# Storage type of the packed edge records (`split`, `rec`, `split_records`) and the views through which the engines reach them

A Trainium2 kernel in raw Bass, reviewed for correctness before it was run.

## The reference

~~~python
import numpy as np
import jax
import jax.numpy as jnp
def _softmax(x, axis=-1):
    return jax.nn.softmax(x, axis=axis)
def _gelu(x):
    return jax.nn.gelu(x, approximate=True)
def _silu(x):
    return jax.nn.silu(x)
def _sigmoid(x):
    return jax.nn.sigmoid(x)
def _layernorm(x, axis=-1, eps=1e-05):
    m = jnp.mean(x, axis=axis, keepdims=True)
    v = jnp.var(x, axis=axis, keepdims=True)
    return (x - m) / jnp.sqrt(v + eps)
def _scatter_add(tgt, idx, src, axis=0):
    return tgt.at[idx].add(src)
def _segment_sum(src, seg, n):
    return jax.ops.segment_sum(src, seg, n)
kernel_name = 'mk_gnn_resnorm_d1_gnn_r32_cc0365'
def setup_inputs(seed: int=0):
    np.random.seed(seed)
    _w = jnp.asarray
    def _rec_inputs():
        import jax
        import jax.numpy as jnp
        _gk = jax.random.key(seed)
        x = -0.0004402 + 1 * jax.random.normal(jax.random.fold_in(_gk, 1), (3125, 16), jnp.float32)
        src = jax.random.randint(jax.random.fold_in(_gk, 2), (100000,), 0, 3125, jnp.int32)
        dst = jax.random.randint(jax.random.fold_in(_gk, 3), (100000,), 0, 3125, jnp.int32)
        _o = jnp.argsort(dst, stable=True)
        src = src[_o]
        dst = dst[_o]
        edge_attr_16 = -3.57403e-05 + 0.999761 * jax.random.normal(jax.random.fold_in(_gk, 12), (100000, 16), jnp.float32)
        return (x, src, dst, edge_attr_16)
    x, src, dst, edge_attr_16 = _rec_inputs()
    def _L0_gnn_setup():
        import jax, jax.numpy as jnp
        import numpy as np
        N_NODES = 30000
        N_EDGES = 9375
        IN_FEATS = 16
        OUT_FEATS = 16
        EDGE_DIM = 16
        key = jax.random.key(seed)
        ks = jax.random.split(key, 8)
        feat = jax.random.normal(ks[0], (N_NODES, IN_FEATS), dtype=jnp.float32)
        efeat = jax.random.normal(ks[1], (N_EDGES, EDGE_DIM), dtype=jnp.float32)
        W_msg = jax.random.normal(ks[2], (EDGE_DIM, IN_FEATS * OUT_FEATS), dtype=jnp.float32) * 0.1
        b_msg = jnp.zeros((IN_FEATS * OUT_FEATS,), dtype=jnp.float32)
        W_attn = jax.random.normal(ks[3], (EDGE_DIM, IN_FEATS * OUT_FEATS), dtype=jnp.float32) * 0.1
        b_attn = jnp.zeros((IN_FEATS * OUT_FEATS,), dtype=jnp.float32)
        src = jax.random.randint(ks[4], (N_EDGES,), 0, N_NODES, dtype=jnp.int32)
        dst = jax.random.randint(ks[5], (N_EDGES,), 0, N_NODES, dtype=jnp.int32)
        return {'feat': feat, 'efeat': efeat, 'W_msg': W_msg, 'b_msg': b_msg, 'W_attn': W_attn, 'b_attn': b_attn, 'src': src, 'dst': dst}
    _L0_gnn_all = _L0_gnn_setup()
    _L0_gnn_in = {k: v for k, v in _L0_gnn_all.items() if k in ('W_msg', 'b_msg', 'W_attn', 'b_attn')}
    del _L0_gnn_all
    return {'x': x, 'src': src, 'dst': dst, 'edge_attr_16': edge_attr_16, 'L0_gnn_W_msg': _L0_gnn_in['W_msg'], 'L0_gnn_b_msg': _L0_gnn_in['b_msg'], 'L0_gnn_W_attn': _L0_gnn_in['W_attn'], 'L0_gnn_b_attn': _L0_gnn_in['b_attn']}
def reference(x, src, dst, edge_attr_16, L0_gnn_W_msg, L0_gnn_b_msg, L0_gnn_W_attn, L0_gnn_b_attn):
    import jax
    import jax.numpy as jnp
    def _L0_gnn_ref(feat, efeat, W_msg, b_msg, W_attn, b_attn, src, dst):
        import jax, jax.numpy as jnp
        import numpy as np
        N_NODES = 30000
        N_EDGES = 9375
        IN_FEATS = 16
        OUT_FEATS = 16
        EDGE_DIM = 16
        N, in_f = feat.shape
        E = efeat.shape[0]
        w_m = (efeat @ W_msg + b_msg).reshape(E, in_f, -1)
        w_a = (efeat @ W_attn + b_attn).reshape(E, in_f, -1)
        h_src = feat[src][:, :, None]
        e1 = w_m * h_src
        e2 = w_a * h_src
        seg_max = jax.ops.segment_max(e2, dst, num_segments=N)
        ex = jnp.exp(e2 - seg_max[dst])
        denom = jax.ops.segment_sum(ex, dst, num_segments=N)
        attn = ex / denom[dst]
        ft = jax.ops.segment_sum(e1 * attn, dst, num_segments=N)
        return ft.sum(axis=1)
    x = _layernorm(x + _L0_gnn_ref(x, edge_attr_16, L0_gnn_W_msg, L0_gnn_b_msg, L0_gnn_W_attn, L0_gnn_b_attn, src, dst), axis=-1)
    return x
_drawn_inputs = setup_inputs
def setup_inputs(seed=0):
    import zlib
    import numpy as np
    out = dict(_drawn_inputs(seed))
    spreads = {'L0_gnn_b_msg': (0.0, 0.1), 'L0_gnn_b_attn': (0.0, 0.1)}
    factors = {}
    for name, (base, spread) in spreads.items():
        noise = np.random.default_rng([zlib.crc32(name.encode()), seed]).standard_normal(out[name].shape)
        drawn = base * np.exp(spread * noise) if base else spread * noise
        out[name] = jnp.asarray(drawn.astype(out[name].dtype))
    for name, factor in factors.items():
        out[name] = (out[name] * factor).astype(out[name].dtype)
    return out
~~~

## The kernel before

This version produced NaN or inf:

~~~text
NonfiniteError: split has 54 nan elements, 0.03935401119402985%
~~~

Parts that the change does not touch are left out, as marked.

~~~python
from contextlib import ExitStack
import concourse.bass as bass
from concourse import mybir
F32 = mybir.dt.float32
BF16 = mybir.dt.bfloat16
I16 = mybir.dt.int16
I32 = mybir.dt.int32
ALU = mybir.AluOpType
ACT = mybir.ActivationFunctionType
AX = mybir.AxisListType
P = 128
NUM_NODES = 3125
NUM_EDGES = 100000
FEAT = 16
ATT = FEAT * FEAT
BOTH = 2 * ATT
SLOTS = 4
GROUPS = 2
SIDE = SLOTS * GROUPS
NUM_BLOCKS = NUM_EDGES // SLOTS
TILES = -(-(NUM_BLOCKS + NUM_NODES) // (GROUPS * P))
CHUNKS = TILES * GROUPS * P
WIDE = GROUPS * P
RECORDS = 4 * TILES
NODE_COLS = 25
NODE_P = NUM_NODES // NODE_COLS
NUM_SEGS = 250
SEG = NUM_EDGES // NUM_SEGS
KROWS = 6 * FEAT + 4
PARTS = SLOTS * KROWS
DST_AT = PARTS
H_AT = PARTS + 2 * SLOTS
REC = H_AT + 2 * SLOTS * FEAT
PREP_EDGES = 8
PREP_ROWS = NUM_EDGES // PREP_EDGES
PREPS = -(-PREP_ROWS // P)
PREP_RING = 5
PREP_FIRST = 6
LEAD = PREP_FIRST + 4
NEG = -2.0 ** 99
CUT = -2.0 ** 125
SKIP = 60000.0
EPS = 1e-5
RING = 4
OUT_RING = 3
def gnn_kernel(nc, feat_d, src_d, dst_d, seg_rows_d, seg_last_d, x_d, w_d, b_d, out_d):
    chunk_d = nc.dram_tensor("chunk_table", [CHUNKS, 3], F32, kind="Internal").ap()
    split_d = nc.dram_tensor("split_records", [NUM_BLOCKS, REC], BF16, kind="Internal").ap()
    recmax_d = nc.dram_tensor("record_maxima", [RECORDS, ATT], F32, kind="Internal").ap()
    mask_d = nc.dram_tensor("mask_table", [TILES, 3 * WIDE], BF16, kind="Internal").ap()
    rectab_d = nc.dram_tensor("record_table", [4, RECORDS], F32, kind="Internal").ap()
    recidx_d = nc.dram_tensor("record_index", [RECORDS], I32, kind="Internal").ap()
    sums_d = nc.dram_tensor("sums", [CHUNKS, BOTH], F32, kind="Internal").ap()
    with ExitStack() as ctx:
        def sb(name, shape, dt=F32):
            return ctx.enter_context(nc.sbuf_tensor(name, shape, dt))
        def ps(name, shape, dt=F32):
            return ctx.enter_context(nc.psum_tensor(name, shape, dt))
        def sem(name):
            return ctx.enter_context(nc.semaphore(name))
        row_iota = sb("row_iota", [P, P])
        part_iota = sb("part_iota", [P, 1])
        node_iota = sb("node_iota", [P, NODE_COLS + 1])
        chunk_iota = sb("chunk_iota", [TILES, WIDE])
        place_iota = sb("place_iota", [TILES, GROUPS, P])
        ident = sb("ident", [P, P])
        ident16 = sb("ident16", [P, P], BF16)
        before = sb("before", [P, P])
        zeros = sb("zeros", [P, 6 * P])
        ones16 = sb("ones16", [P, FEAT])
        minus_part = sb("minus_part", [P, 1])
        one_col = sb("one_col", [P, 1])
        eps = sb("eps", [P, 1])
# ... lines 74 to 76 left out
        w_neg = sb("w_neg", [1, BOTH], BF16)
        w_rows = sb("w_rows", [KROWS, BOTH], BF16)
        COLS = NODE_COLS + 1
        seg_last = sb("seg_last", [P, NUM_SEGS], I32)
        seg_f = sb("seg_f", [P, COLS])
        seg_i = sb("seg_i", [P, COLS], I32)
        start = sb("start", [P, COLS])
        start_i = sb("start_i", [P, COLS], I32)
        end_i = sb("end_i", [P, COLS], I32)
        blk0 = sb("blk0", [P, COLS])
        blk1 = sb("blk1", [P, COLS])
# ... lines 88 to 91 left out
        chunk0 = sb("chunk0", [P, NODE_COLS])
        chunk0_i = sb("chunk0_i", [P, NODE_COLS], I32)
        entry = sb("entry", [P, NODE_COLS, 3])
        has_edges = sb("has_edges", [P, NODE_COLS])
        table = sb("table", [TILES, WIDE, 3])
        filled = sb("filled", [TILES, 3, WIDE])
        tile_ends = sb("tile_ends", [3, TILES + 1])
        tile_carry = sb("tile_carry", [TILES, 3])
        c_node = sb("c_node", [TILES, WIDE])
        c_off = sb("c_off", [TILES, WIDE])
        c_blk = sb("c_blk", [TILES, WIDE])
        c_begin = sb("c_begin", [TILES, WIDE])
        c_group = sb("c_group", [TILES, WIDE])
        c_at = sb("c_at", [TILES, WIDE])
        c_negrow = sb("c_negrow", [TILES, WIDE])
        c_a = sb("c_a", [TILES, WIDE])
        c_b = sb("c_b", [TILES, WIDE])
        c_mask = sb("c_mask", [TILES, 3 * WIDE], BF16)
        c_rec = sb("c_rec", [TILES, 4, 4])
        t_node = sb("t_node", [P, 2 * TILES])
        t_blk = sb("t_blk", [P, 2 * TILES], I32)
        t_negrow = sb("t_negrow", [P, 2 * TILES])
        edge_feat = sb("edge_feat", [P, PREP_RING, PREP_EDGES * FEAT])
        edge_src = sb("edge_src", [P, PREP_RING, PREP_EDGES], I32)
        in_rest = sb("in_rest", [P, PREP_RING, PREP_EDGES, FEAT])
        split = sb("split", [P, PREP_RING, 2, REC], BF16)
        rec = sb("rec", [P, RING, GROUPS, REC], BF16)
        partsT = sb("partsT", [KROWS, 2, SIDE * P], BF16)
        em = sb("em", [P, RING, SIDE, FEAT, 2, FEAT])
        max4 = sb("max4", [P, 4, FEAT, FEAT])
        chunk_max = sb("chunk_max", [P, 2, GROUPS * ATT])
        mask = sb("mask", [P, 2, 3 * WIDE], BF16)
        fwd_max = sb("fwd_max", [P, 2 * WIDE])
        chunk_fwd = sb("chunk_fwd", [P, GROUPS * ATT])
        end_onehot = sb("end_onehot", [P, 2, WIDE])
        off_diag = sb("off_diag", [P, WIDE])
        node_max = sb("node_max", [P, 2, GROUPS * ATT])
        row_onehot = sb("row_onehot", [P, RING, GROUPS, P])
        off_row = sb("off_row", [P, GROUPS, P])
        sum_rows = sb("sum_rows", [P, OUT_RING, GROUPS, BOTH])
        rec_max = sb("rec_max", [TILES, 4, ATT])
        rec_node = sb("rec_node", [P, RECORDS])
        rec_target = sb("rec_target", [1, RECORDS])
        rec_from = sb("rec_from", [TILES, 4])
        rec_from_i = sb("rec_from_i", [TILES, 4], I32)
        rec_flag = sb("rec_flag", [TILES, 4])
        rec_idx = sb("rec_idx", [TILES, 4], I32)
        rec_idxrow = sb("rec_idxrow", [1, RECORDS], I32)
        r_masks = sb("r_masks", [P, 3, RECORDS])
        r_weight = sb("r_weight", [P, 2, RECORDS])
        r_shift = sb("r_shift", [P, 2, RECORDS])
        x_rows = sb("x_rows", [P, NODE_COLS * FEAT])
# ... lines 144 to 151 left out
        em_flat = em[:, :, :, :, :, :].rearrange("p r s i m o -> p (r s i m o)")
        sub_rows = em_flat[:, 0:COLS * SEG].bitcast(I32).rearrange("p (c e) -> p c e", c=COLS)
        less_at = COLS * SEG
        seg_less = em_flat[:, 0:COLS * NUM_SEGS].rearrange("p (c e) -> p c e", c=COLS)
        sub_less = em_flat[:, less_at:less_at + 2 * SEG].rearrange("p (u e) -> p u e", u=2)
        def region(at, k, width):
            return em_flat[:, at:at + k * width].rearrange("p (k r) -> p k r", k=k)
        r_rows = region(0, 4, BOTH)
        r_grouped = region(4 * BOTH, 4, BOTH)
# ... lines 161 to 189 left out
        w_placed = sem("w_placed")
        in_landed = [sem(f"in_landed{u}") for u in range(PREP_RING)]
        in_part1 = sem("in_part1")
        in_rest1 = sem("in_rest1")
        in_part2 = sem("in_part2")
        in_rest2 = sem("in_rest2")
        in_part3 = sem("in_part3")
        h_landed = [sem(f"h_landed{u}") for u in range(PREP_RING)]
        split_stored = [sem(f"split_stored{u}") for u in range(PREP_RING)]
        rec_landed = [sem(f"rec_landed{u}") for u in range(RING)]
        inv_ready = sem("inv_ready")
        h_fixed = sem("h_fixed")
# ... lines 202 to 242 left out
        out_stored = sem("out_stored")
        block = ctx.enter_context(nc.Block())
        def bc(ap, axis, shape):
            return ap.unsqueeze(axis).to_broadcast(shape)
        FIRST, LAST = -4, TILES + 2
        def tile(t):
            return 0 <= t < TILES
        def prep(q):
            return 0 <= q < PREPS
        def prep_rows(q):
            return min(P, PREP_ROWS - q * P)
        def since(eng, s, count):
            if count > 0:
                eng.wait_ge(s, count)
        def rounds(t, ring):
            return 16 * (t // ring + 1)
        @block.sync
        def _(sp):
            def load_prep(q):
                if not prep(q):
                    return
                u, n = q % PREP_RING, prep_rows(q)
                since(sp, split_stored[u], 16 * (q // PREP_RING))
                sp.dma_start(edge_feat[0:n, u, :], feat_d[q * P:q * P + n, :]).then_inc(in_landed[u], 16)
                sp.dma_start(edge_src[0:n, u, :], src_d[q * P:q * P + n, :]).then_inc(in_landed[u], 16)
                sp.dma_start(split[0:n, u, :, DST_AT:H_AT].bitcast(I32),
                             dst_d[q * P:q * P + n, :].rearrange("p (b s) -> p b s", b=2)
                             ).then_inc(in_landed[u], 16)
            def store_prep(q):
                if not prep(q):
                    return
                u, n = q % PREP_RING, prep_rows(q)
                sp.wait_ge(in_landed[u], 48 * (q // PREP_RING + 1))
                sp.wait_ge(in_part3, q + 1)
                sp.wait_ge(h_landed[u], PREP_EDGES * rounds(q, PREP_RING))
                sp.dma_start(split_d[2 * q * P:2 * (q * P + n), :].rearrange("(p b) w -> p (b w)", b=2),
                             split[0:n, u, :, :].rearrange("p b w -> p (b w)")).then_inc(split_stored[u], 16)
            sp.dma_start(seg_last[:, :], seg_last_d.partition_broadcast(P)).then_inc(loads, 16)
            load_prep(0)
            sp.dma_start(w_all[0:16, :], w_d).then_inc(loads, 16)
            sp.dma_start(w_all[16:17, :], b_d).then_inc(loads, 16)
            for q in range(1, PREP_RING):
                load_prep(q)
            sp.wait_ge(consts, 1)
            sp.dma_start(chunk_d.rearrange("(t j) c -> t (j c)", t=TILES), zeros[0:TILES, :]).then_inc(zeroed, 16)
            sp.wait_ge(w_split, 1)
            for k, part in enumerate([0, 1, 2, 0, 1, 0]):
                sp.dma_start(w_rows[16 * k:16 * k + 16, :], w_part[0:16, part, :]).then_inc(w_placed, 16)
            for part in range(3):
                sp.dma_start(w_rows[96 + part:97 + part, :], w_part[16:17, part, :]).then_inc(w_placed, 16)
            sp.dma_start(w_rows[99:100, :], w_neg[:, :]).then_inc(w_placed, 16)
            sp.dma_start(x_rows[0:NODE_P, :], x_d.rearrange("(p r) f -> p (r f)", p=NODE_P)).then_inc(x_landed, 16)
            store_prep(0)
            load_prep(5)
# ... lines 297 to 313 left out
            def store_maxima(t):
                if tile(t):
                    sp.wait_ge(max_copied, t + 1)
                    for e in range(2):
                        at = e * (P - 1)
                        sp.dma_start(recmax_d[4 * t:4 * t + 4, :].rearrange("(g e) k -> e g k", e=2)[e:e + 1, :, :],
                                     node_max[at:at + 1, t % 2, :].rearrange("p (g k) -> p g k", g=GROUPS)
                                     ).then_inc(recmax_stored[t % 2], 16)
            def store_sums(t):
# ... lines 323 to 346 left out
                sp.dma_start(rec_max[:, a, :], recmax_d[a * TILES:(a + 1) * TILES, :]).then_inc(recmax_landed, 16)
            sp.wait_ge(recidx_stored, 16)
            with nc.allow_non_contiguous_dma(reason="440 indices"):
                sp.dma_start(rec_idx[:, :], recidx_d.rearrange("(a t) -> t a", a=4)).then_inc(recidx_landed, 16)
            sp.wait_ge(f_out, 1)
            sp.dma_start(out_d.rearrange("(p r) f -> p (r f)", p=NODE_P), out_rows[0:NODE_P, :]).then_inc(out_stored, 16)
            sp.wait_ge(out_stored, 16)
        @block.gpsimd
        def _(pool):
            def iota(out, pattern, mult):
                nc.gpsimd.iota(out, pattern, base=0, channel_multiplier=mult,
                               allow_small_or_imprecise_dtypes=True).then_inc(iotas, 1)
            iota(row_iota[:, :], [[1, P]], 0)
            iota(part_iota[:, :], [[0, 1]], 1)
            iota(node_iota[:, :], [[1, COLS]], NODE_COLS)
            iota(chunk_iota[:, :], [[1, WIDE]], WIDE)
            iota(place_iota[:, :, :], [[0, GROUPS], [1, P]], 0)
            def gather(out, src, idx):
                return nc.gpsimd.indirect_dma_start(out, None, src, bass.IndirectOffsetOnAxis(idx, 0))
            def gather_features(q):
                if not prep(q):
                    return
                u, n = q % PREP_RING, prep_rows(q)
                pool.wait_ge(in_landed[u], 48 * (q // PREP_RING + 1))
                for e in range(PREP_EDGES):
                    at = H_AT + 2 * FEAT * (e % SLOTS)
                    gather(split[0:n, u, e // SLOTS, at:at + 2 * FEAT].bitcast(F32), x_d,
                           edge_src[0:n, u, e:e + 1]).then_inc(h_landed[u], 16)
            gather_features(0)
            pool.wait_ge(seg_ready, 1)
            for j in range(COLS):
                gather(sub_rows[:, j, :], seg_rows_d, seg_i[:, j:j + 1]).then_inc(sub_landed[j // 4], 16)
            gather_features(1)
            pool.wait_ge(entry_ready, 1)
            pool.wait_ge(zeroed, 16)
            for j in range(NODE_COLS):
                n = NODE_P + 1 if j == 0 else NODE_P
                nc.gpsimd.indirect_dma_start(chunk_d, bass.IndirectOffsetOnAxis(chunk0_i[0:n, j:j + 1], 0),
                                             entry[0:n, j, :], None).then_inc(entry_stored, 16)
            for q in range(2, PREP_FIRST):
                gather_features(q)
            pool.wait_ge(chunk_cols, 6)
            def gather_records(t):
                if not tile(t):
                    return
                v = t % RING
                q = min(t, PREPS - 1)
                pool.wait_ge(split_stored[q % PREP_RING], rounds(q, PREP_RING))
                since(pool, times_h, 4 * (t - RING + 1))
                since(pool, t_ready, t - RING + 1)
                for g in range(GROUPS):
                    col = GROUPS * t + g
                    gather(rec[:, v, g, :], split_d, t_blk[:, col:col + 1]).then_inc(rec_landed[v], 16)
            for t in range(FIRST, LAST + 1):
                gather_records(t + 4)
                gather_features(t + LEAD)
            for u in range(OUT_RING):
                since(pool, rows_stored[u], 16 * ((TILES - 1 - u) // OUT_RING + 1))
            pool.wait_ge(from_ready, 1)
            for a in range(4):
                gather(r_rows[0:TILES, a, :], sums_d, rec_from_i[:, a:a + 1]).then_inc(r_loaded, 16)
            last_row = pool.to_reg(CHUNKS - 1)
            pool.wait_ge(recidx_landed, 16)
            pool.wait_ge(r_placed, 4)
            for a in range(4):
                nc.gpsimd.indirect_dma_start(sums_d, bass.IndirectOffsetOnAxis(rec_idx[:, a:a + 1], 0),
                                             r_back[0:TILES, a, :], None,
                                             bounds_check=last_row, oob_is_err=False).then_inc(r_stored, 16)
            pool.wait_ge(r_stored, 64)
            for j in range(NODE_COLS):
                gather(fin[0:NODE_P, j, :], sums_d, chunk0_i[0:NODE_P, j:j + 1]).then_inc(f_loaded[j // 5], 16)
        @block.scalar
        def _(act):
            act.wait_ge(consts, 1)
            def place(q, n, lo, copies):
                u = q % PREP_RING
                at = split[0:n, u, :, 0:PARTS].rearrange("p b (s k) -> p b s k", s=SLOTS)
                return at[:, :, :, lo:lo + FEAT * copies].rearrange("p b s (d k) -> p (b s) d k", d=copies)
            def part1(q):
                if not prep(q):
                    return
                u, n = q % PREP_RING, prep_rows(q)
                act.wait_ge(in_landed[u], 48 * (q // PREP_RING + 1))
                x = edge_feat[0:n, u, :].rearrange("p (e k) -> p e k", k=FEAT)
                nc.scalar.copy(split_part(q, n, 0, 3), bc(x, 2, [n, PREP_EDGES, 3, FEAT])).then_inc(in_part1, 1)
            def split_part(q, n, lo, copies):
                u = q % PREP_RING
                whole = split[0:n, u, :, 0:PARTS].rearrange("p b (s k) -> p b s k", s=SLOTS)
                return whole[:, :, :, lo:lo + FEAT * copies].rearrange("p b s (d k) -> p b s d k", d=copies)
            def part2(q):
                if not prep(q):
                    return
                u, n = q % PREP_RING, prep_rows(q)
                act.wait_ge(in_rest1, q + 1)
                nc.scalar.copy(split_part(q, n, 48, 2),
                               bc(in_rest[0:n, u, :, :], 2, [n, PREP_EDGES, 2, FEAT])).then_inc(in_part2, 1)
            def part3(q):
                if not prep(q):
                    return
                u, n = q % PREP_RING, prep_rows(q)
                act.wait_ge(in_rest2, q + 1)
                nc.scalar.copy(split_part(q, n, 80, 1),
                               in_rest[0:n, u, :, :].unsqueeze(2)).then_inc(in_part3, 1)
            for q in range(PREP_FIRST):
                part1(q)
                part2(q - 1)
                part3(q - 2)
            act.wait_ge(chunk_cols, 6)
            def row_places(t):
                if not tile(t):
                    return
                since(act, sums_ready, 2 * (t - RING + 1))
                for g in range(GROUPS):
                    col = GROUPS * t + g
                    nc.scalar.activation(off_row[:, g, :], row_iota[:, :], ACT.Abs,
                                         bias=t_negrow[:, col:col + 1]).then_inc(row_off, 1)
                for g in range(GROUPS):
                    act.wait_ge(row_off, 2 * t + g + 1)
                    nc.scalar.activation(row_onehot[:, t % RING, g, :], off_row[:, g, :], ACT.Relu,
                                         bias=one_col[:, 0:1], scale=-1.0).then_inc(onehot_ready, 1)
            def end_places(t):
# ... lines 468 to 477 left out
            def exponents(t):
                if not tile(t):
                    return
                act.wait_ge(shifted, t + 1)
                e = em[:, t % RING, :, :, 0, :]
                nc.scalar.activation(e, e, ACT.Exp).then_inc(exp_done, 1)
            def copy_parts(t):
# ... lines 485 to 487 left out
                since(act, prod_ready, 4 * (t - 1))
                nc.scalar.copy(partsT[:, t % 2, :], bank_t[0:KROWS, :]).then_inc(t_copied, 1)
            def copy_forward(t):
                if not tile(t):
# ... lines 492 to 536 left out
        def _(pe):
# ... lines 538 to 562 left out
                if not tile(t):
                    return
                pe.wait_ge(fwd_done, t + 1)
                for a in range(2):
                    for g in range(GROUPS):
                        mm = nc.tensor.transpose(bank_max[:, g * ATT + a * P:g * ATT + (a + 1) * P],
                                                 fwd_max[:, a * WIDE + g * P:a * WIDE + (g + 1) * P], ident[:, :])
                mm.then_inc(fwd_back, 1)
            def pick_ends(t):
                if not tile(t):
                    return
                pe.wait_ge(fwd_copied, t + 1)
                pe.wait_ge(end_ready, t + 1)
                for g in range(GROUPS):
                    mm = nc.tensor.matmul(bank_max[:, g * ATT:(g + 1) * ATT], end_onehot[:, t % 2, g * P:(g + 1) * P],
                                          chunk_fwd[:, g * ATT:(g + 1) * ATT], start=True, stop=True)
                mm.then_inc(max_back, 1)
            def turn_parts(t):
                if not tile(t):
                    return
                pe.wait_ge(inv_ready, t + 1)
                since(pe, t_copied, t)
                for k in range(SIDE):
                    s, g = k // GROUPS, k % GROUPS
                    mm = nc.tensor.transpose(bank_t[0:KROWS, k * P:(k + 1) * P],
                                             rec[:, t % RING, g, s * KROWS:(s + 1) * KROWS], ident16[:, :])
                mm.then_inc(t_ready, 1)
            def products(t, j):
                if not tile(t):
                    return
                if j == 0:
                    pe.wait_ge(t_copied, t + 1)
                since(pe, times_h, 4 * t + j - 1)
                for g in range(GROUPS):
                    k = GROUPS * j + g
                    mm = nc.tensor.matmul(bank_prod[j % 2][:, g, :], partsT[:, t % 2, k * P:(k + 1) * P],
                                          w_rows[:, :], start=True, stop=True)
                mm.then_inc(prod_ready, 1)
            def sum_slots(t, g, slots):
                if not tile(t):
                    return
                if slots[0] == 0:
                    pe.wait_ge(weighted, 2 * (t + 1))
                    pe.wait_ge(onehot_ready, 2 * (t + 1))
                    since(pe, sums_copied, 2 * t - 1 + g)
                for s in slots:
                    mm = nc.tensor.matmul(bank_sum[g][:, :], row_onehot[:, t % RING, g, :],
                                          em[:, t % RING, s * GROUPS + g, :, :, :].rearrange("p i m o -> p (i m o)"),
                                          start=(s == 0), stop=(s == SLOTS - 1))
                if slots[-1] == SLOTS - 1:
                    mm.then_inc(sums_ready, 1)
            for t in range(FIRST, LAST + 1):
# ... lines 615 to 634 left out
            for m in range(2):
                for a in range(2):
                    k = 2 * m + a
                    for c in range(4):
                        nc.tensor.transpose(bank_prod[m][:, a, c * TILES:(c + 1) * TILES],
                                            r_grouped[0:TILES, c, k * P:(k + 1) * P],
                                            ident[0:TILES, 0:TILES]).then_inc(r_t, 1)
            pe.wait_ge(r_total, 1)
            for c in range(4):
                for k in range(4):
                    nc.tensor.transpose(bank_prod[c // 2][0:TILES, c % 2, k * P:(k + 1) * P],
                                        r_acc[:, k, c * TILES:(c + 1) * TILES], ident[:, :]).then_inc(r_turned, 1)
        @block.vector
        def _(v_eng):
            count = [0]
            def link(ins):
                count[0] += 1
                ins.then_inc(dve, 1)
                v_eng.wait_ge(dve, count[0])
            V = nc.vector
            def rest1(q):
                if not prep(q):
                    return
                u, n = q % PREP_RING, prep_rows(q)
                v_eng.wait_ge(in_part1, q + 1)
                first = split[0:n, u, :, 0:PARTS].rearrange("p b (s k) -> p b s k", s=SLOTS)[:, :, :, 0:FEAT]
                V.tensor_tensor(in_rest[0:n, u, :, :].rearrange("p (b s) k -> p b s k", b=2),
                                edge_feat[0:n, u, :].rearrange("p (b s k) -> p b s k", b=2, s=SLOTS), first,
                                ALU.subtract).then_inc(in_rest1, 1)
            def rest2(q):
                if not prep(q):
                    return
                u, n = q % PREP_RING, prep_rows(q)
                v_eng.wait_ge(in_part2, q + 1)
                second = split[0:n, u, :, 0:PARTS].rearrange("p b (s k) -> p b s k", s=SLOTS)[:, :, :, 48:48 + FEAT]
                r = in_rest[0:n, u, :, :].rearrange("p (b s) k -> p b s k", b=2)
                V.tensor_tensor(r, r, second, ALU.subtract).then_inc(in_rest2, 1)
            for u in range(PREP_RING):
                link(V.memset(split[:, u, :, 0:PARTS].rearrange("p b (s k) -> p b s k", s=SLOTS)[:, :, :, 96:100], 1.0))
            link(V.memset(one_col[:, :], 1.0))
            link(V.memset(eps[:, :], EPS))
            link(V.memset(ones16[:, :], 1.0))
            link(V.memset(w_neg[:, :], 0.0))
            link(V.memset(w_neg[:, :].rearrange("p (i m o) -> p i m o", m=2, o=FEAT)[:, :, 0, :], NEG))
            v_eng.wait_ge(iotas, 5)
            link(V.tensor_scalar(minus_part[:, :], part_iota[:, :], -1.0, None, ALU.mult))
            V.memset(zeros[:, :], 0.0).then_inc(consts, 1)
            v_eng.wait_ge(consts, 1)
            v_eng.wait_ge(loads, 48)
            link(V.tensor_tensor(seg_less[:, :, :], bc(seg_last[:, :], 1, [P, COLS, NUM_SEGS]),
                                 bc(node_iota[:, :], 2, [P, COLS, NUM_SEGS]), ALU.is_lt))
            link(V.tensor_reduce(tmp[:, :], seg_less[:, :, :], AX.X, ALU.add))
            link(V.tensor_scalar(seg_f[:, :], tmp[:, :], float(NUM_SEGS - 1), None, ALU.min))
            V.tensor_copy(seg_i[:, :], seg_f[:, :]).then_inc(seg_ready, 1)
            link(V.tensor_scalar(before[:, :], row_iota[:, :], part_iota[:, 0:1], None, ALU.is_gt))
            link(V.tensor_scalar(ident[:, :], row_iota[:, :], part_iota[:, 0:1], None, ALU.is_equal))
            link(V.tensor_scalar(ident16[:, :], row_iota[:, :], part_iota[:, 0:1], None, ALU.is_equal))
            link(V.tensor_copy(w_part[:, 0, :], w_all[:, :]))
            link(V.tensor_tensor(w_rest[:, :], w_all[:, :], w_part[:, 0, :], ALU.subtract))
            link(V.tensor_copy(w_part[:, 1, :], w_rest[:, :]))
            link(V.tensor_tensor(w_rest[:, :], w_rest[:, :], w_part[:, 1, :], ALU.subtract))
            V.tensor_copy(w_part[:, 2, :], w_rest[:, :]).then_inc(w_split, 1)
            for q in range(PREP_RING):
                rest1(q)
                rest2(q - 1)
# ... lines 700 to 747 left out
            link(V.tensor_tensor(c_blk[:, :], chunk_iota[:, :], c_off[:, :], ALU.subtract))
            link(V.tensor_scalar(c_blk[:, :], c_blk[:, :], float(NUM_BLOCKS - 1), None, ALU.min))
            link(V.tensor_tensor(c_at[:, :], c_begin[:, :], c_group[:, :], ALU.max))
            link(V.tensor_tensor(c_negrow[:, :], c_group[:, :], c_at[:, :], ALU.subtract))
            link(V.tensor_tensor(c_a[:, 1:WIDE], c_node[:, 1:WIDE], c_node[:, 0:WIDE - 1], ALU.not_equal))
            for g in range(GROUPS):
                lo, hi = g * P, (g + 1) * P
                for a in range(2):
                    link(V.tensor_scalar(c_mask[:, a * WIDE + lo + 1:a * WIDE + hi], c_a[:, lo + 1:hi], CUT, None, ALU.mult))
                link(V.memset(c_b[:, hi - 1:hi], float(P - 1)))
                link(V.tensor_scalar(c_b[:, lo:hi - 1], c_a[:, lo + 1:hi], 1.0, -float(P), ALU.subtract, ALU.mult))
                link(V.tensor_tensor(c_b[:, lo:hi - 1], c_b[:, lo:hi - 1], row_iota[0:TILES, 0:P - 1], ALU.add))
                back = slice(hi - 1, lo - 1 if lo else None, -1)
                link(V.tensor_tensor_scan(c_off[:, back], zeros[0:TILES, 0:P], c_b[:, back], float(P), ALU.add, ALU.min))
            V.tensor_copy(c_mask[:, 2 * WIDE:3 * WIDE], c_off[:, :]).then_inc(chunk_ready, 1)
            for k, cols_of in enumerate([t_node, t_blk, t_negrow]):
                for g in range(GROUPS):
                    v_eng.wait_ge(chunk_ps, 2 * k + g + 1)
                    V.tensor_copy(cols_of[:, g:2 * TILES:2], bank_sum[g][:, k * P:k * P + TILES]).then_inc(chunk_cols, 1)
            v_eng.wait_ge(chunk_cols, 6)
            def ends(ap):
                return ap.rearrange("t (g j) -> t g j", g=GROUPS)[:, :, 0:P:P - 1]
            def records_of(k):
                return c_rec[:, k, :].rearrange("t (g e) -> t g e", g=GROUPS)
            link(V.tensor_copy(records_of(0), ends(c_node[:, :])))
            link(V.tensor_copy(records_of(1), ends(c_begin[:, :])))
            link(V.tensor_copy(records_of(2), ends(c_at[:, :])))
            link(V.memset(c_rec[:, 3, :], 1.0))
            V.tensor_scalar(records_of(3)[:, :, 1], ends(c_negrow[:, :])[:, :, 1], 0.0, None,
                            ALU.is_lt).then_inc(chunk_ready, 1)
            v_eng.wait_ge(chunk_ready, 2)
            def invalid_slots(t):
                if not tile(t):
                    return
                v = t % RING
                v_eng.wait_ge(rec_landed[v], 2 * rounds(t, RING))
                dst = rec[:, v, :, DST_AT:H_AT].bitcast(I32)
                flags = rec[:, v, :, KROWS - 1:PARTS:KROWS]
                V.tensor_tensor(flags, dst, bc(t_node[:, GROUPS * t:GROUPS * (t + 1)], 2, [P, GROUPS, SLOTS]),
                                ALU.not_equal).then_inc(inv_ready, 1)
            def fix_features(t):
                if not tile(t):
                    return
                v = t % RING
                v_eng.wait_ge(inv_ready, t + 1)
                flags = rec[:, v, :, KROWS - 1:PARTS:KROWS].bitcast(I16)
                for g in range(GROUPS):
                    V.copy_predicated(rec[:, v, g, H_AT:REC].bitcast(F32).rearrange("p (s k) -> p s k", s=SLOTS),
                                      bc(flags[:, g, :], 2, [P, SLOTS, FEAT]),
                                      bc(ones16[:, :], 1, [P, SLOTS, FEAT])).then_inc(h_fixed, 1)
            def times_features(t, j):
                if not tile(t):
                    return
                v = t % RING
                if j == 0:
                    v_eng.wait_ge(h_fixed, 2 * (t + 1))
                    since(v_eng, sums_ready, 2 * (t - RING + 1))
                v_eng.wait_ge(prod_ready, 4 * t + j + 1)
                h = rec[:, v, :, H_AT + 2 * FEAT * j:H_AT + 2 * FEAT * (j + 1)].bitcast(F32)
                V.tensor_tensor(em[:, v, 2 * j:2 * j + 2, :, :, :].rearrange("p s i m o -> p s i (m o)"),
                                bank_prod[j % 2][:, :, :].rearrange("p s (i x) -> p s i x", i=FEAT),
                                bc(h, 3, [P, GROUPS, FEAT, 2 * FEAT]), ALU.mult).then_inc(times_h, 1)
            def run_forward(t):
                if not tile(t):
                    return
                v_eng.wait_ge(mask_landed[t % 2], rounds(t, 2))
                v_eng.wait_ge(maxT_ready, t + 1)
                since(v_eng, fwd_back, t)
                V.tensor_tensor_scan(fwd_max[:, :], mask[:, t % 2, 0:2 * WIDE], bank_max[:, :], CUT, ALU.add,
                                     ALU.max).then_inc(fwd_done, 1)
            def weigh(t, half):
                if not tile(t):
                    return
                v_eng.wait_ge(exp_done, t + 1)
                m = em[:, t % RING, 4 * half:4 * half + 4, :, 1, :]
                V.tensor_tensor(m, m, em[:, t % RING, 4 * half:4 * half + 4, :, 0, :], ALU.mult).then_inc(weighted, 1)
            def max_slots(t):
                if not tile(t):
                    return
                v = t % RING
                v_eng.wait_ge(times_h, 4 * (t + 1))
                V.tensor_tensor(max4[:, :, :, :], em[:, v, 0:4, :, 0, :], em[:, v, 4:8, :, 0, :],
                                ALU.max).then_inc(max_half, 1)
            def max_chunks(t):
# ... lines 832 to 838 left out
            def shift(t):
                if not tile(t):
                    return
                v_eng.wait_ge(max_copied, t + 1)
                e = em[:, t % RING, :, :, 0, :].rearrange("p (s g) i o -> p s (g i) o", g=GROUPS)
                m = node_max[:, t % 2, :].rearrange("p (x o) -> p x o", o=FEAT)
                V.tensor_tensor(e, e, bc(m, 1, [P, SLOTS, GROUPS * FEAT, FEAT]), ALU.subtract).then_inc(shifted, 1)
            for t in range(FIRST, LAST + 1):
                q = t + LEAD
# ... lines 848 to 924 left out
def kernel(x, src, dst, edge_attr_16, L0_gnn_W_msg, L0_gnn_b_msg, L0_gnn_W_attn, L0_gnn_b_attn):
    import numpy as np
    import concourse.bacc as bacc
    from concourse.bass_utils import run_bass_kernel_spmd
    src, dst = np.asarray(src), np.asarray(dst)
    w = np.stack([np.asarray(L0_gnn_W_attn).reshape(FEAT, FEAT, FEAT),
                  np.asarray(L0_gnn_W_msg).reshape(FEAT, FEAT, FEAT)], axis=2).reshape(FEAT, BOTH)
    b = np.stack([np.asarray(L0_gnn_b_attn).reshape(FEAT, FEAT),
                  np.asarray(L0_gnn_b_msg).reshape(FEAT, FEAT)], axis=1).reshape(1, BOTH)
    arrays = {
        "features": np.asarray(edge_attr_16).reshape(PREP_ROWS, PREP_EDGES * FEAT),
        "src": src.reshape(PREP_ROWS, PREP_EDGES),
        "dst": dst.reshape(PREP_ROWS, PREP_EDGES),
        "dst_segments": dst.reshape(NUM_SEGS, SEG),
        "dst_seg_last": np.ascontiguousarray(dst[SEG - 1::SEG]),
        "x": np.asarray(x),
        "w": w,
# ... lines 942 to 944 left out
    args = [nc.dram_tensor(f"in_{k}", a.shape, mybir.dt.from_np(a.dtype), kind="ExternalInput").ap()
            for k, a in arrays.items()]
    out = nc.dram_tensor("out_0", (NUM_NODES, FEAT), F32, kind="ExternalOutput").ap()
# ... lines 948 to 951 left out
~~~

## The change

Each block of four edges travels as one packed record: bf16 feature parts, int32 destinations and fp32 source features. The change declares the record as int32 words in SBUF and DRAM, so that stores and gathers move plain words instead of reading fp32 bit patterns as bf16. The feature parts are reached through bf16 views `split16` and `rec16`, the invalid flags through `rec16_bits`, and the source features through fp32 views. Offsets are restated in words, and the record keeps its byte layout.

~~~diff
--- before.py
+++ after.py
@@ -27,11 +27,11 @@
 NUM_SEGS = 250
 SEG = NUM_EDGES // NUM_SEGS
 KROWS = 6 * FEAT + 4
 PARTS = SLOTS * KROWS
-DST_AT = PARTS
-H_AT = PARTS + 2 * SLOTS
-REC = H_AT + 2 * SLOTS * FEAT
+DST_AT = PARTS // 2
+H_AT = DST_AT + SLOTS
+WORDS = H_AT + SLOTS * FEAT
 PREP_EDGES = 8
 PREP_ROWS = NUM_EDGES // PREP_EDGES
 PREPS = -(-PREP_ROWS // P)
 PREP_RING = 5
@@ -44,9 +44,9 @@
 RING = 4
 OUT_RING = 3
 def gnn_kernel(nc, feat_d, src_d, dst_d, seg_rows_d, seg_last_d, x_d, w_d, b_d, out_d):
     chunk_d = nc.dram_tensor("chunk_table", [CHUNKS, 3], F32, kind="Internal").ap()
-    split_d = nc.dram_tensor("split_records", [NUM_BLOCKS, REC], BF16, kind="Internal").ap()
+    split_d = nc.dram_tensor("split_records", [NUM_BLOCKS, WORDS], I32, kind="Internal").ap()
     recmax_d = nc.dram_tensor("record_maxima", [RECORDS, ATT], F32, kind="Internal").ap()
     mask_d = nc.dram_tensor("mask_table", [TILES, 3 * WIDE], BF16, kind="Internal").ap()
     rectab_d = nc.dram_tensor("record_table", [4, RECORDS], F32, kind="Internal").ap()
     recidx_d = nc.dram_tensor("record_index", [RECORDS], I32, kind="Internal").ap()
@@ -113,10 +113,13 @@
         t_negrow = sb("t_negrow", [P, 2 * TILES])
         edge_feat = sb("edge_feat", [P, PREP_RING, PREP_EDGES * FEAT])
         edge_src = sb("edge_src", [P, PREP_RING, PREP_EDGES], I32)
         in_rest = sb("in_rest", [P, PREP_RING, PREP_EDGES, FEAT])
-        split = sb("split", [P, PREP_RING, 2, REC], BF16)
-        rec = sb("rec", [P, RING, GROUPS, REC], BF16)
+        split = sb("split", [P, PREP_RING, 2, WORDS], I32)
+        split16 = split[:, :, :, 0:PARTS // 2].bitcast(BF16)
+        rec = sb("rec", [P, RING, GROUPS, WORDS], I32)
+        rec16 = rec[:, :, :, 0:PARTS // 2].bitcast(BF16)
+        rec16_bits = rec[:, :, :, 0:PARTS // 2].bitcast(I16)
         partsT = sb("partsT", [KROWS, 2, SIDE * P], BF16)
         em = sb("em", [P, RING, SIDE, FEAT, 2, FEAT])
         max4 = sb("max4", [P, 4, FEAT, FEAT])
         chunk_max = sb("chunk_max", [P, 2, GROUPS * ATT])
@@ -264,9 +267,9 @@
                 u, n = q % PREP_RING, prep_rows(q)
                 since(sp, split_stored[u], 16 * (q // PREP_RING))
                 sp.dma_start(edge_feat[0:n, u, :], feat_d[q * P:q * P + n, :]).then_inc(in_landed[u], 16)
                 sp.dma_start(edge_src[0:n, u, :], src_d[q * P:q * P + n, :]).then_inc(in_landed[u], 16)
-                sp.dma_start(split[0:n, u, :, DST_AT:H_AT].bitcast(I32),
+                sp.dma_start(split[0:n, u, :, DST_AT:H_AT],
                              dst_d[q * P:q * P + n, :].rearrange("p (b s) -> p b s", b=2)
                              ).then_inc(in_landed[u], 16)
             def store_prep(q):
                 if not prep(q):
@@ -368,10 +371,10 @@
                     return
                 u, n = q % PREP_RING, prep_rows(q)
                 pool.wait_ge(in_landed[u], 48 * (q // PREP_RING + 1))
                 for e in range(PREP_EDGES):
-                    at = H_AT + 2 * FEAT * (e % SLOTS)
-                    gather(split[0:n, u, e // SLOTS, at:at + 2 * FEAT].bitcast(F32), x_d,
+                    at = H_AT + FEAT * (e % SLOTS)
+                    gather(split[0:n, u, e // SLOTS, at:at + FEAT].bitcast(F32), x_d,
                            edge_src[0:n, u, e:e + 1]).then_inc(h_landed[u], 16)
             gather_features(0)
             pool.wait_ge(seg_ready, 1)
             for j in range(COLS):
@@ -417,12 +420,8 @@
                 gather(fin[0:NODE_P, j, :], sums_d, chunk0_i[0:NODE_P, j:j + 1]).then_inc(f_loaded[j // 5], 16)
         @block.scalar
         def _(act):
             act.wait_ge(consts, 1)
-            def place(q, n, lo, copies):
-                u = q % PREP_RING
-                at = split[0:n, u, :, 0:PARTS].rearrange("p b (s k) -> p b s k", s=SLOTS)
-                return at[:, :, :, lo:lo + FEAT * copies].rearrange("p b s (d k) -> p (b s) d k", d=copies)
             def part1(q):
                 if not prep(q):
                     return
                 u, n = q % PREP_RING, prep_rows(q)
@@ -430,9 +429,9 @@
                 x = edge_feat[0:n, u, :].rearrange("p (e k) -> p e k", k=FEAT)
                 nc.scalar.copy(split_part(q, n, 0, 3), bc(x, 2, [n, PREP_EDGES, 3, FEAT])).then_inc(in_part1, 1)
             def split_part(q, n, lo, copies):
                 u = q % PREP_RING
-                whole = split[0:n, u, :, 0:PARTS].rearrange("p b (s k) -> p b s k", s=SLOTS)
+                whole = split16[0:n, u, :, :].rearrange("p b (s k) -> p b s k", s=SLOTS)
                 return whole[:, :, :, lo:lo + FEAT * copies].rearrange("p b s (d k) -> p b s d k", d=copies)
             def part2(q):
                 if not prep(q):
                     return
@@ -584,9 +583,9 @@
                 since(pe, t_copied, t)
                 for k in range(SIDE):
                     s, g = k // GROUPS, k % GROUPS
                     mm = nc.tensor.transpose(bank_t[0:KROWS, k * P:(k + 1) * P],
-                                             rec[:, t % RING, g, s * KROWS:(s + 1) * KROWS], ident16[:, :])
+                                             rec16[:, t % RING, g, s * KROWS:(s + 1) * KROWS], ident16[:, :])
                 mm.then_inc(t_ready, 1)
             def products(t, j):
                 if not tile(t):
                     return
@@ -656,22 +655,22 @@
                 if not prep(q):
                     return
                 u, n = q % PREP_RING, prep_rows(q)
                 v_eng.wait_ge(in_part1, q + 1)
-                first = split[0:n, u, :, 0:PARTS].rearrange("p b (s k) -> p b s k", s=SLOTS)[:, :, :, 0:FEAT]
+                first = split16[0:n, u, :, :].rearrange("p b (s k) -> p b s k", s=SLOTS)[:, :, :, 0:FEAT]
                 V.tensor_tensor(in_rest[0:n, u, :, :].rearrange("p (b s) k -> p b s k", b=2),
                                 edge_feat[0:n, u, :].rearrange("p (b s k) -> p b s k", b=2, s=SLOTS), first,
                                 ALU.subtract).then_inc(in_rest1, 1)
             def rest2(q):
                 if not prep(q):
                     return
                 u, n = q % PREP_RING, prep_rows(q)
                 v_eng.wait_ge(in_part2, q + 1)
-                second = split[0:n, u, :, 0:PARTS].rearrange("p b (s k) -> p b s k", s=SLOTS)[:, :, :, 48:48 + FEAT]
+                second = split16[0:n, u, :, :].rearrange("p b (s k) -> p b s k", s=SLOTS)[:, :, :, 48:48 + FEAT]
                 r = in_rest[0:n, u, :, :].rearrange("p (b s) k -> p b s k", b=2)
                 V.tensor_tensor(r, r, second, ALU.subtract).then_inc(in_rest2, 1)
             for u in range(PREP_RING):
-                link(V.memset(split[:, u, :, 0:PARTS].rearrange("p b (s k) -> p b s k", s=SLOTS)[:, :, :, 96:100], 1.0))
+                link(V.memset(split16[:, u, :, :].rearrange("p b (s k) -> p b s k", s=SLOTS)[:, :, :, 96:100], 1.0))
             link(V.memset(one_col[:, :], 1.0))
             link(V.memset(eps[:, :], EPS))
             link(V.memset(ones16[:, :], 1.0))
             link(V.memset(w_neg[:, :], 0.0))
@@ -780,20 +779,20 @@
                 if not tile(t):
                     return
                 v = t % RING
                 v_eng.wait_ge(rec_landed[v], 2 * rounds(t, RING))
-                dst = rec[:, v, :, DST_AT:H_AT].bitcast(I32)
-                flags = rec[:, v, :, KROWS - 1:PARTS:KROWS]
+                dst = rec[:, v, :, DST_AT:H_AT]
+                flags = rec16[:, v, :, KROWS - 1:PARTS:KROWS]
                 V.tensor_tensor(flags, dst, bc(t_node[:, GROUPS * t:GROUPS * (t + 1)], 2, [P, GROUPS, SLOTS]),
                                 ALU.not_equal).then_inc(inv_ready, 1)
             def fix_features(t):
                 if not tile(t):
                     return
                 v = t % RING
                 v_eng.wait_ge(inv_ready, t + 1)
-                flags = rec[:, v, :, KROWS - 1:PARTS:KROWS].bitcast(I16)
+                flags = rec16_bits[:, v, :, KROWS - 1:PARTS:KROWS]
                 for g in range(GROUPS):
-                    V.copy_predicated(rec[:, v, g, H_AT:REC].bitcast(F32).rearrange("p (s k) -> p s k", s=SLOTS),
+                    V.copy_predicated(rec[:, v, g, H_AT:WORDS].bitcast(F32).rearrange("p (s k) -> p s k", s=SLOTS),
                                       bc(flags[:, g, :], 2, [P, SLOTS, FEAT]),
                                       bc(ones16[:, :], 1, [P, SLOTS, FEAT])).then_inc(h_fixed, 1)
             def times_features(t, j):
                 if not tile(t):
@@ -802,9 +801,9 @@
                 if j == 0:
                     v_eng.wait_ge(h_fixed, 2 * (t + 1))
                     since(v_eng, sums_ready, 2 * (t - RING + 1))
                 v_eng.wait_ge(prod_ready, 4 * t + j + 1)
-                h = rec[:, v, :, H_AT + 2 * FEAT * j:H_AT + 2 * FEAT * (j + 1)].bitcast(F32)
+                h = rec[:, v, :, H_AT + FEAT * j:H_AT + FEAT * (j + 1)].bitcast(F32)
                 V.tensor_tensor(em[:, v, 2 * j:2 * j + 2, :, :, :].rearrange("p s i m o -> p s i (m o)"),
                                 bank_prod[j % 2][:, :, :].rearrange("p s (i x) -> p s i x", i=FEAT),
                                 bc(h, 3, [P, GROUPS, FEAT, 2 * FEAT]), ALU.mult).then_inc(times_h, 1)
             def run_forward(t):
~~~

## The check

The check is the build for the chip, then a run in the instruction-level simulator with its race detector on. The run must end, and the outputs must be finite and agree with the reference within bounds. The ways it can end:

A. it passes
B. a data race: two accesses to the same memory (SBUF, PSUM or DRAM) that nothing orders, a PSUM bank conflict among them
C. a semaphore race: a wait that different increments can meet, or an increment or clear that is not ordered with a wait and can change what the wait sees
D. deadlock or hang: instructions wait on each other for ever, whether the build finds the cycle, the simulator stops, or the run times out
E. NaN or inf turns up in an output or on the way
F. wrong values: finite, but they differ from the reference by more than the check allows
G. a read of memory that was never written or still holds another tile's data, or an access out of bounds
H. the build refuses the kernel: no space, an operand or instruction that the hardware rules do not allow, or a check of the builder such as low-precision accumulation
I. the chip stops the program with an error

## The review, before the run

**The reported NaN.** 54 elements at 0.03935% means 137,216 elements, which is 128 × 2 × 536. That is exactly the source of `store_prep` for a full prep, read as bf16. The low halves of the gathered fp32 features are nearly random 16-bit patterns. About 254 in 65,536 of them decode as bf16 NaN, so 16,384 halves give about 64. The data was sound and only its type was wrong. As int32, the store and the gather into `rec` no longer interpret those bits as floats.

**Layout.** `PARTS` = 400 bf16 = 200 words, `DST_AT` = 200, `H_AT` = 204, `WORDS` = 268. A record is 1072 bytes, as before (536 × 2). SBUF size and every byte address are unchanged. Slot s starts at word 50·s, and the memset of 96:100 covers words 48 and 49 of a slot. No word is shared between the memset and the part copies.

**Views.**
- `split16` and `rec16` slice whole words with unit step, so the bitcast doubles the last dim and the outer steps. The old code already bitcast sliced records in the other direction.
- `KROWS - 1:PARTS:KROWS` on `rec16` gives 99, 199, 299 and 399, one per slot.
- `transpose` still sees bf16 beside `ident16`. `copy_predicated` still sees an I16 mask and fp32 data; bf16 1.0 is a nonzero I16.
- `times_features` takes `H_AT + FEAT * j`, slot j for both groups. This matches `k = GROUPS * j + g` in `products`.
- The removed `place` has no visible caller. No visible code still uses `REC`.

**Prep ring, 5 slots.** `load_prep` waits for `split_stored[u]` at 16·(q//5). `store_prep` waits for 48 per round on `in_landed`, `in_part3` at q+1, and 128 per round on `h_landed`. These are the full counts of three loads and eight gathers. `gather_features` waits for `in_landed`, which follows the previous store of that slot. The last prep has 84 rows and every access is cut to `n`. All 268 words are written before the store.

**Gather from `split_d`.** Tile t needs blocks below 256·(t+1), and prep t stores rows up to there. The pool waits for each prep in turn, clamped to 97. Padding chunks have `c_blk` clamped to 24999 and fall in late tiles, after prep 97. Later preps store other rows while gathers run, so this is safe at actual addresses. A detector that counted the whole table as read would object.

**`rec` ring, 4 slots.** The gather for t waits for `times_h` at 4·(t−3) and `t_ready` at t−3. These cover the DVE and PE readers of tile t−4. Two gathers give 32 per round, and `invalid_slots` waits for `2 * rounds(t, RING)`. Flags go to PE behind `inv_ready`, and the fixed features to the multiply behind `h_fixed`.

**Numerics.** An invalid slot gets h = 1 and attention −2^99. For a node that has edges, its exponential is 0, so its message contributes 0. The sentinel row (`NODE_P + 1` when j == 0) gives padding chunks node 3125, whose sums should reach no real node. `CUT` twice is −2^126, still finite. Three bf16 parts keep close to fp32 accuracy.

**Pool order.** `gather_records(t+4)` needs preps whose features were gathered earlier. `gather_features(t+10)` needs the store of prep t+5, which also comes from earlier work. No cycle appears in the visible code.

**Least trust.** The old run stopped at a record store, so the main loop, the record merge and the final gathers may not have run in this form. Part of them is not shown. The concurrent DRAM traffic on `split_d` and the unordered scatters into `chunk_d` and `sums_d` come next.

Chances: A 59%, B 11%, C 4%, D 5%, E 6%, F 7%, G 3%, H 4%, I 1%.

Forecast: A

## The result

The version failed with a data race.

~~~text
PsumBankConflict: PSUM bank conflict (core 0): DVE READ(bank_sum0) and the earlier PE WRITE(bank_sum0) both use PSUM bank 6, partitions 0-31, and nothing orders them: the earlier instruction is PE instruction #8 and engine DVE is only synchronized with PE instructions through #4. Two engines may not access one 2048-byte PSUM bank within the same 32-partition quadrant at the same time, reads included and whether or not their bytes overlap (here partitions 0-127 on PE and 0-127 on DVE): the bank is one single-ported RAM per partition and the hardware does not arbitrate. On trn2 the NEFF runs to completion and NRT reports TRAINIUM_NC_ERROR_TYPE_PSUM_COLLISION (NRT_EXEC_COMPLETED_WITH_ERR, code 1004), a colliding read can return corrupted data and a colliding Activation or DVE write is mostly dropped; measured for every pairing of a PE write, an Activation read or write and a DVE read or write in one block, clean across quadrants and across banks. Order the two with a semaphore wait, or put them on different banks. (neuron-cc's scheduler fences such pairs, in a pass concourse does not run; Tile serializes the accesses to each PSUM bank.)
Prior Instruction I-9340 :  PE Matmult out=[dt.float32@bank_sum0_set+256:[[512, 128], [1, 110]]] in=[dt.float32@ident_set:[[128, 110], [1, 110]], dt.float32@c_negrow_set:[[256, 110], [1, 128]]] start_tensor_calc=True stop_tensor_calc=True is_transpose=True tile_size=(128, 128) tile_position=(0, 0)  update:S[chunk_ps]++1
Current Instruction I-15382 : DVE TensorCopy wait:S[chunk_ps]>=1 out=[dt.float32@t_node_set:[[220, 128], [2, 110]]] in=[dt.float32@bank_sum0_set:[[512, 128], [1, 110]]]  update:S[chunk_cols]++1
~~~

## The repair

A later version passed the same check. Against the failing version:

~~~diff
--- before.py
+++ after.py
@@ -292,18 +292,19 @@
             for k, part in enumerate([0, 1, 2, 0, 1, 0]):
                 sp.dma_start(w_rows[16 * k:16 * k + 16, :], w_part[0:16, part, :]).then_inc(w_placed, 16)
             for part in range(3):
                 sp.dma_start(w_rows[96 + part:97 + part, :], w_part[16:17, part, :]).then_inc(w_placed, 16)
             sp.dma_start(w_rows[99:100, :], w_neg[:, :]).then_inc(w_placed, 16)
             sp.dma_start(x_rows[0:NODE_P, :], x_d.rearrange("(p r) f -> p (r f)", p=NODE_P)).then_inc(x_landed, 16)
             store_prep(0)
             load_prep(5)
             store_prep(1)
+            load_prep(6)
             sp.wait_ge(entry_stored, 16 * NODE_COLS)
             sp.dma_start(table[:, :, :], chunk_d.rearrange("(t j) c -> t j c", t=TILES)).then_inc(table_landed, 16)
             sp.wait_ge(chunk_ready, 1)
             sp.dma_start(mask_d, c_mask[:, :]).then_inc(masks_stored, 16)
             sp.wait_ge(chunk_ready, 2)
             for k in range(4):
                 sp.dma_start(rectab_d[k, :].rearrange("(t r) -> t r", r=4), c_rec[:, k, :]).then_inc(rectab_stored, 16)
             sp.wait_ge(masks_stored, 16)
             for q in range(2, PREP_FIRST - 2):
@@ -755,19 +756,19 @@
                     link(V.tensor_scalar(c_mask[:, a * WIDE + lo + 1:a * WIDE + hi], c_a[:, lo + 1:hi], CUT, None, ALU.mult))
                 link(V.memset(c_b[:, hi - 1:hi], float(P - 1)))
                 link(V.tensor_scalar(c_b[:, lo:hi - 1], c_a[:, lo + 1:hi], 1.0, -float(P), ALU.subtract, ALU.mult))
                 link(V.tensor_tensor(c_b[:, lo:hi - 1], c_b[:, lo:hi - 1], row_iota[0:TILES, 0:P - 1], ALU.add))
                 back = slice(hi - 1, lo - 1 if lo else None, -1)
                 link(V.tensor_tensor_scan(c_off[:, back], zeros[0:TILES, 0:P], c_b[:, back], float(P), ALU.add, ALU.min))
             V.tensor_copy(c_mask[:, 2 * WIDE:3 * WIDE], c_off[:, :]).then_inc(chunk_ready, 1)
             for k, cols_of in enumerate([t_node, t_blk, t_negrow]):
                 for g in range(GROUPS):
-                    v_eng.wait_ge(chunk_ps, 2 * k + g + 1)
+                    v_eng.wait_ge(chunk_ps, 6)
                     V.tensor_copy(cols_of[:, g:2 * TILES:2], bank_sum[g][:, k * P:k * P + TILES]).then_inc(chunk_cols, 1)
             v_eng.wait_ge(chunk_cols, 6)
             def ends(ap):
                 return ap.rearrange("t (g j) -> t g j", g=GROUPS)[:, :, 0:P:P - 1]
             def records_of(k):
                 return c_rec[:, k, :].rearrange("t (g e) -> t g e", g=GROUPS)
             link(V.tensor_copy(records_of(0), ends(c_node[:, :])))
             link(V.tensor_copy(records_of(1), ends(c_begin[:, :])))
             link(V.tensor_copy(records_of(2), ends(c_at[:, :])))
~~~

## Which parts matter

Each of these was run through the same check:

- only the part of the repair at lines 301 to 301 (from `sp.wait_ge(entry_stored, 16 * NODE_COLS)`) of the failing version: failed with a data race, as before
- only the part of the repair at lines 764 to 764 (from `v_eng.wait_ge(chunk_ps, 2 * k + g + 1)`) of the failing version: deadlocked ("DeadlockException: Deadlock detected! / simulate(): machine quiescent with 53 timeline(s) still parked — deadlock: /   core 0 I-120: parked on SemWait { wait: SyncWait { sync_type: semaphore, id: 141, ant_name: Some("in_part3"), wait_mode: sem_ge_imm, wait_value: Some(5), wait_reg: None }, receive_overhead_ns: 0 }")

## Why

**The lines.** The fault is in the vector engine's copy of the chunk columns:

`v_eng.wait_ge(chunk_ps, 2 * k + g + 1)`
`V.tensor_copy(cols_of[:, g:2 * TILES:2], bank_sum[g][:, k * P:k * P + TILES]).then_inc(chunk_cols, 1)`

Each wait covers the one transpose whose columns are about to be read. The three values of `k` lie at columns 0, 128 and 256 of the same `bank_sum[g]`. That tensor has a pitch of 512 fp32 elements, which is one 2 KiB bank. The wait protects the bytes but not the bank.

**The message.** TILES is 110. The DVE instruction is the copy into `t_node` from column 0 of `bank_sum0`, so k = 0 and g = 0, and it waits for `chunk_ps` at 1. The PE instruction reads `c_negrow` and writes `bank_sum0` at element 256, so k = 2 and g = 0. By the wait formula this is increment 2·2 + 0 + 1 = 5.

The message puts this write at PE instruction #8 and says DVE is synchronized through #4. If the six transposes run consecutively, #4 is increment 1 and #8 is increment 5, which agrees. The first copy may therefore run while PE still writes later columns of the same bank.

The copies for k = 1 have the same weakness. The copy for g = 0 waits for 3 while increment 5 may still be to come, and the copy for g = 1 waits for 4 while increment 6 may still be to come.

**The change under review.** It does not touch these lines. The earlier version stopped on NaN in a record store. `store_prep(0)` and `store_prep(1)` come before the chunk table load in SP's order. With the records typed as int32, the run got past them and reached the copy. The race was uncovered, not created.

**The repair.** `v_eng.wait_ge(chunk_ps, 6)` makes every copy wait for all six transposes. The old waits already reached 6, so the value is attainable. This is a real ordering, so it cures the fault. By the same count, a wait of `5 + g` would cover the last of the six transposes into each copy's own `bank_sum[g]` (not run).

`load_prep(6)` has nothing to do with the race: alone, it failed as before. It removes a second fault, which the wait-only run exposed as a deadlock on `in_part3` at 5.

**The deadlock.**
- **Waiter.** The only shown wait on `in_part3` is in `store_prep` on SP, and `q + 1` = 5 gives `store_prep(4)`. The shown SP setup names stores 0 and 1 and then enters a loop over 2 and 3, so store 4 most likely comes after all of these.
- **Holder.** `part3(4)` on the scalar engine must give the fifth increment. The scalar engine's shown setup loop ends with `part3(3)`, so `part3(4)` comes later, in lines left out.
- **Missing link.** If the loop continues the setup's pattern, `part1(6)` precedes `part3(4)`. It waits for `in_landed[1]` at 96, which needs `load_prep(6)`. The pool's `gather_features(t + LEAD)` at t = −4 needs the same load. SP is then at `store_prep(4)` without having issued it, and the repair issues it directly after `store_prep(1)`.

**Not settled.** The body of SP's loop over 2 and 3 and the main loops of SP and the scalar engine are left out. The repair adds a load 6, removes none and passes, so the failing version most likely lacked load 6 altogether; a second one later would count `in_landed[1]` twice. Only one of the 53 parked timelines is printed. Both parts of the repair are needed to pass.

## On a chip

Yes, it could do harm. The Trainium skill's page "PSUM — Partial Sum Buffer" says that the hardware does not arbitrate a PE write against a VectorE read in one bank and quadrant: the run ends with status 1004, and the colliding read mostly returns wrong data, even at disjoint columns. Here such a read fills `t_node`, and the k = 1 copies fill `t_blk`, the row index of the record gathers; whether the two overlap in time on a chip was not run.

## The review in hindsight

The review never examined `chunk_ps` or `bank_sum`. It saw that the old run had stopped early, but went on: "so the main loop, the record merge and the final gathers may not have run in this form." That list skips the setup stage between the first stores and the main loop, where the failure lay. It gave B 11%, and the open race risks it named were DRAM traffic through `split_d`, `chunk_d` and `sums_d`; it named no PSUM bank.

The PE writer is left out, so the race could not be proved, but the DVE loop was enough to suspect it. `bank_sum[g][:, k * P:k * P + TILES]` puts three values of `k` in one bank, and `2 * k + g + 1` lets the first copy start after one of six increments.

"No cycle appears in the visible code" was limited to what could be read, and SP's loop body is left out. The preceding sentence is right that `gather_features(t+10)` needs the store of prep t+5, but it passes over the load in between, for which the gather waits. At t = −4 that is `load_prep(6)`, which stands in no visible SP line. That should have been named as an open point.

The analysis of the NaN and the new layout agrees with the later run, which got past the first stores.

## What to carry to other kernels

When a change removes an early stop, review the whole code after that point as unrun, starting with the next setup stage, even where the diff touches nothing. For every PSUM read, list all the accesses that other engines make to that bank and quadrant and check that each is ordered before or after the read, not only the write to the columns being read. Several small results packed into one bank and drained one by one behind a rising count are the pattern to look for. A check that stops at the first fault can hide a second, as the deadlock here shows.
